# A change to a kernel

A Trainium2 kernel in raw Bass. Each change is traced through the code before it is run; then its result is given, and at the end why.

## The inputs

From the reference program:

~~~python
kernel_name = 'mk_seq_postln_d1_jaxref_r8_17b564'
~~~

The reference program's inputs, by name, type and shape:

~~~text
L0_attn_x: float32 [16, 512, 128]
L0_attn_Wz: float32 [128, 256]
L0_attn_Win: float32 [128, 648]
L0_attn_Wzg: float32 [256, 512]
L0_attn_Wout: float32 [512, 128]
L0_attn_dt_bias: float32 [8]
L0_attn_A_log: float32 [8]
L0_attn_D_param: float32 [8]
L0_ffn_P_w: float32 [64, 128]
L0_ffn_U1: float32 [12, 64]
L0_ffn_U2: float32 [12, 64]
L0_ffn_U3: float32 [12, 64]
L0_ffn_W1: float32 [12, 512, 128]
L0_ffn_W2: float32 [12, 128, 512]
L0_ffn_b2: float32 [12, 128]
~~~

## The kernel

This version passes the check below. Parts that the changes do not touch are left out, as marked.

~~~python
from contextlib import ExitStack
import numpy as np
import concourse.bass as bass
from concourse import mybir
F32 = mybir.dt.float32
F32R = mybir.dt.float32r
I32 = mybir.dt.int32
U32 = mybir.dt.uint32
ALU = mybir.AluOpType
ACT = mybir.ActivationFunctionType
AX = mybir.AxisListType
P = 128
D = 128
NB, T = 16, 512
NC = T // P
H, HD, NS = 8, 64, 64
NQ = H // 2
DI = H * HD
DZ = 2 * D
NK = DZ // P
E, TOPK = 12, 3
HID = 512
NH = HID // P
NG = E * D // T
EG = E // NG
NR = 3
WCOLS = 32
B2ROW = E * NC
LN_EPS = 1e-5
LOG_EXP = "natural_log_exp_and_others"
MIX_USES = (
# ... lines 32 to 39 left out
MIX_USE = {u[0]: n for n, u in enumerate(MIX_USES)}
NX = 2
class Batch:
    def __init__(self, reg, off):
        self.reg, self.off = reg, off
    def prev(self):
        return Batch(self.reg, self.off - 1)
# ... lines 47 to 54 left out
def layer_program(nc, x, Wz, Win, Wzg, Wout, dt_bias, A_log, D_param, P_w, U1T, U2T, U3T, W1T, W2T, b2, out):
    ctx = ExitStack()
    with ctx:
        def sb(name, shape, dt=F32):
            return ctx.enter_context(nc.sbuf_tensor(name, shape, dt))
# ... lines 60 to 70 left out
        ident = ident4[:, 0:P]
# ... lines 72 to 74 left out
        x_in = sb("x_in", [P, NC, D])
        xT = sb("xT", [P, T])
        xT_hi, xT_lo = sb("xT_hi", [P, T], F32R), sb("xT_lo", [P, T], F32R)
        BT, CT = sb("BT", [P, T]), sb("CT", [P, T])
# ... lines 79 to 81 left out
        Gh = [sb(f"Gh{n}", [P, NC, P]) for n in range(2)]
        Wt = sb("Wt", [P, 2, 2 * T])
        S, St = sb("S", [P, NC - 1, NQ * HD]), sb("St", [P, NQ * HD])
# ... lines 85 to 87 left out
        seg_b = [sb(f"seg_b{n}", [P, T]) for n in range(2)]
# ... lines 89 to 98 left out
        rows = sb("rows", [P, P])
        row_b = [sb(f"row_b{n}", [P, T]) for n in range(2)]
        dw_dram = nc.dram_tensor("dw_rows", (E, T), F32, kind="Internal").ap()
        dA_dram = nc.dram_tensor("dA_rows", (H, T), F32, kind="Internal").ap()
        cum_dram = nc.dram_tensor("cum_rows", (H, T), F32, kind="Internal").ap()
# ... lines 104 to 106 left out
        acc = sb("acc", [P, NC, D])
# ... lines 108 to 110 left out
        lg = fbuf[:, 3, 0:NC * NR * E].rearrange("p (g e) -> p g e", e=E)
# ... lines 112 to 118 left out
        xb = [ctx.enter_context(nc.psum_tensor(f"mix_bank{n}", [P, T], F32)) for n in range(NX)]
        hb = [ctx.enter_context(nc.psum_tensor(f"exp_bank{n}", [P, T], F32)) for n in range(NH)]
        rb = ctx.enter_context(nc.psum_tensor("turn_bank", [P, T], F32))
        unit = ctx.enter_context(nc.psum_tensor("unit_bank", [P, T], F32))
        prods = {}
        def product(name, n, step=1):
            prods[name] = Product(ctx.enter_context(nc.semaphore(name)), name, n, step)
        for name, n in dict(
            ps_xT=1, xT=1, xT_lo=1, ps_dtB=1, dt_raw=1, dt_v=15, dt_s=2, dt_q=1, a_split=1, ps_BC=1, BC=1,
            ps_z=NK, tanh=NK, silu=NK, silu_hi=NK, silu_lo=NK, ps_X=NC, Xd=NC, ps_zg=NQ, zg=NQ,
            ps_dA=1, dA=1, ecum=1, ps_G=1, Gm=1, ps_ends=1, ends=1, end_dt=1, Xde=NC - 1,
            ps_st=2, state=NC - 1, st_tmp=NC - 2, ctd=NQ, scan=H, G_dt=H, G_skip=H, W=H,
            ps_yq=NQ, gated=NQ, ps_out=1, v=1,
            ln1_v=7, ln1_s=2, x1=1, ps_x1T=1, x1T=1, ps_lg=1, lg=1, rt_v=8, rt_s=1, dw=1, ps_dwT=1, dwT=1,
            xw=E, xw_hi=E, xw_lo=E, ps_h=E - 1, ps_h_full=NH, gelu=NH,
            gelu_hi=NH, gelu_lo=NH // 2, gelu_lo_v=NH // 2, ps_b2=1, acc=1,
            ps_y=NC * NG, comb=NC * (E + 1), ln2_v=7, ln2_s=2, o=1,
        ).items():
            product(name, n)
        product("x_in", 1, 16)
        product("stored", 1, 16)
        product("dw_out", 1, 16)
        product("rates_out", 2, 16)
        for n in range(2):
            product(f"row_in{n}", E // 2, 16)
            product(f"seg_in{n}", H // 2, 16)
            product(f"ctd_in{n}", NQ, 16)
        sems = {n: ctx.enter_context(nc.semaphore("set_" + n)) for n in
                ("win", "wz", "wzg", "wbdt", "small", "decay_par", "ring0", "ring1", "ring2", "ring3",
                 "late0", "late1", "late2", "late3", "late4", "b2_in", "w_hi", "w_lo0", "w_lo1",
                 "ident", "masks", "cast", "chain", "alog", "neg_a", "ps_r", "router", "pad", "zero")}
        waited = {}
        def wait(eng, name, b, k=None):
            p = prods[name]
            v = b.off * p.n * p.step + (p.n if k is None else k) * p.step
            seen = waited.setdefault(id(eng), {})
            if (b.reg is None and v <= 0) or seen.get(name, -10**9) >= v:
                return
            seen[name] = v
            eng.wait_ge(p.sem, v if b.reg is None else b.reg * (p.n * p.step) + v)
            if eng is SP:
                alone(SP)
        def alone(eng):
            eng.nop(nofuse=True)
        def sig(name, ins):
            p = prods[name]
            p.done += 1
            ins.then_inc(p.sem, p.step)
        def link(eng, name, b, ins, count):
            count[0] += 1
            sig(name, ins)
            wait(eng, name, b, count[0])
        def mm3(ps, pairs, start=True, stop=True, before=lambda j: None):
            last = None
            n = len(pairs)
            for j, (s_hi, s_lo, m_hi, m_lo) in enumerate(pairs):
                before(j)
                nc.tensor.matmul(ps, s_hi, m_hi, start=start and j == 0, stop=False)
                nc.tensor.matmul(ps, s_hi, m_lo, start=False, stop=False)
                last = nc.tensor.matmul(ps, s_lo, m_hi, start=False, stop=stop and j == n - 1)
            return last
        def mix_bank(b, use):
            n = MIX_USE[use]
            if n >= NX:
                before, owner = n - NX, b
            else:
                before, owner = max(m for m in range(len(MIX_USES)) if m % NX == n), b.prev()
            name, reader, k = MIX_USES[before]
            wait(nc.tensor, reader, owner.prev() if name == "dwT" else owner, k)
            return xb[n % NX]
        def bank_of(use):
            return xb[MIX_USE[use] % NX]
        tok = lambda c: slice(c * P, (c + 1) * P)
        PE, DVE, AC, PO, SP = nc.tensor, nc.vector, nc.scalar, nc.gpsimd, nc.sync
        NCAST = 7
        mix_stage = Xd[:, :, :].rearrange("p c n -> p (c n)")
        st_win, st_wz = mix_stage[:, 0:648], mix_stage[:, 648:904]
        st_wzg = mix_stage[:, 904:904 + NK * DI].rearrange("p (k n) -> p k n", k=NK)
        def round_rest(n, src, hi, lo, scale=None):
            if scale is None:
                DVE.tensor_copy(hi, src).then_inc(sems["chain"], 1)
            DVE.wait_ge(sems["chain"], n)
            if scale is None:
                DVE.tensor_tensor(lo, src, hi.bitcast(F32), ALU.subtract).then_inc(sems["cast"], 1)
            else:
                DVE.scalar_tensor_tensor(lo, src, scale, hi.bitcast(F32), ALU.mult, ALU.subtract).then_inc(sems["cast"], 1)
        def setup(eng):
            if eng is SP:
                SP.dma_start(x_in[:, :, :], x[0].rearrange("(c p) d -> p c d", p=P)).then_inc(prods["x_in"].sem, 16)
                SP.dma_start(st_win, Win[:, :]).then_inc(sems["win"], 16)
                SP.dma_start(st_wz, Wz[:, :]).then_inc(sems["wz"], 16)
# ... lines 210 to 220 left out
            if eng is PO:
                PO.memset(ident4[:, :], 0.0).then_inc(sems["ident"], 1)
                PO.wait_ge(sems["ident"], 1)
                PO.affine_select(out=ident4[:, :], in_=ident4[:, :], compare_op=ALU.not_equal, fill=1.0, base=0,
                                 pattern=[[0, NC], [-1, P]], channel_multiplier=1).then_inc(sems["ident"], 1)
                PO.memset(wbdt[:, :], 0.0).then_inc(sems["pad"], 1)
                PO.memset(ut, 0.0).then_inc(sems["pad"], 1)
                PO.memset(b2_sb[:, :], 0.0).then_inc(sems["pad"], 1)
                PO.memset(rows[:, :], 0.0).then_inc(sems["pad"], 1)
                PO.memset(BT[:, :], 0.0).then_inc(sems["pad"], 1)
                PO.memset(cum_t[:, :], 0.0).then_inc(sems["pad"], 1)
# ... lines 232 to 246 left out
            if eng is PE:
                PE.wait_ge(sems["ident"], 2)
            if eng is AC:
                AC.wait_ge(sems["pad"], 6)
        def setup_z(eng):
# ... lines 252 to 255 left out
            if eng is PE:
                PE.wait_ge(sems["cast"], 1)
                PE.wait_ge(sems["wbdt"], 2)
        def setup_zg(eng):
            if eng is AC:
                AC.wait_ge(sems["wzg"], 16)
                AC.activation(wzg_hi[:, :, :], st_wzg, ACT.Copy, scale=0.5).then_inc(sems["chain"], 1)
            if eng is DVE:
                DVE.wait_ge(sems["masks"], 6)
                DVE.wait_ge(sems["ident"], 2)
                DVE.tensor_copy(strict_r[:, :], strict).then_inc(sems["cast"], 1)
                DVE.tensor_copy(iota_e[:, :], iota_i[:, :]).then_inc(sems["cast"], 1)
                DVE.tensor_copy(unit[:, :], ident4[:, :]).then_inc(sems["cast"], 1)
                round_rest(4, st_wzg, wzg_hi[:, :, :], wzg_lo[:, :, :], 0.5)
                DVE.wait_ge(sems["cast"], NCAST)
                DVE.wait_ge(sems["decay_par"], 48)
            if eng is PE:
                PE.wait_ge(sems["cast"], NCAST)
        NW, RING, LATE = 2 * E, 4, 5
        N1 = 14
        late_stage = [acc[:, :, :].rearrange("p c d -> p (c d)"), Gh[0][:, :, :].rearrange("p c t -> p (c t)"),
                      Gh[1][:, :, :].rearrange("p c t -> p (c t)"), seg_b[0][:, :], seg_b[1][:, :]]
        def w_tile(k):
            if k < E:
                return W1T[:, k, :], w1_hi[:, k, :], w1_lo[:, k, :]
            kc, g = divmod(k - E, NG)
            cols = slice(g * T, (g + 1) * T)
            return W2T[kc * P:(kc + 1) * P, cols], w2_hi[:, kc, cols], w2_lo[:, kc, cols]
        def w_stage(k):
            if k < N1:
                return fbuf[:, k % RING, :], sems[f"ring{k % RING}"], 16 * (k // RING + 1)
            return late_stage[(k - N1) % LATE], sems[f"late{(k - N1) % LATE}"], 16 * ((k - N1) // LATE + 1)
        def on_dve(k):
            return k < N1 and k % 2 == 1
        def rests(k):
            return (k + 1) // 2 if on_dve(k) else (k // 2 + 1 if k < N1 else k - N1 // 2 + 1)
        def load_w(eng, ks):
            for k in ks:
                at, landed, n = w_stage(k)
                if eng is SP:
                    old = k - RING if k < N1 else k - LATE
                    if old >= (0 if k < N1 else N1):
                        SP.wait_ge(sems["w_hi"], old + 1)
                        SP.wait_ge(sems["w_lo1" if on_dve(old) else "w_lo0"], rests(old))
                        SP.wait_ge(landed, n - 16)
                    SP.dma_start(at, w_tile(k)[0]).then_inc(landed, 16)
        def split_w(eng, ks):
            for k in ks:
                _, hi, lo = w_tile(k)
                at, landed, n = w_stage(k)
                if eng is AC:
                    AC.wait_ge(landed, n)
                    AC.copy(hi, at).then_inc(sems["w_hi"], 1)
                if eng is (DVE if on_dve(k) else PO):
                    eng.wait_ge(sems["w_hi"], k + 1)
                    eng.tensor_tensor(lo, at, hi.bitcast(F32), ALU.subtract).then_inc(sems["w_lo1" if on_dve(k) else "w_lo0"], 1)
                if k + RING < N1:
                    load_w(eng, [k + RING])
        def load_b2(eng):
            if eng is SP:
                for c in range(NC):
                    SP.dma_start(b2_sb[B2ROW + c:B2ROW + E * NC:NC, c, :], b2[:, :]).then_inc(sems["b2_in"], 16)
        def late_free(eng):
            if eng is SP:
                wait(SP, "W", Batch(None, 0))
                wait(SP, "scan", Batch(None, 0))
        def late_over(eng):
            if eng is SP:
                SP.wait_ge(sems["w_lo0"], rests(NW - 1))
        def first_weights_ready(eng):
            if eng in (PE, DVE, AC):
                eng.wait_ge(sems["w_lo0"], rests(N1 - 2))
                eng.wait_ge(sems["w_lo1"], rests(N1 - 1))
                eng.wait_ge(sems["w_hi"], N1)
        def second_weights_ready(eng):
            if eng is PE:
                PE.wait_ge(sems["b2_in"], 16 * NC)
            if eng in (PE, AC, DVE):
                eng.wait_ge(sems["w_lo0"], rests(NW - 1))
        def neg_a_ready(eng):
            if eng is AC:
                AC.wait_ge(sems["decay_par"], 48)
# ... lines 338 to 342 left out
                PO.wait_ge(sems["neg_a"], 1)
        def router_product(eng):
            if eng is PE:
                PE.wait_ge(sems["small"], 16 * 5)
                PE.wait_ge(sems["pad"], 6)
                PE.matmul(rb[:, 0:NR * E], pw, ut[:, 0:NR * E], start=True, stop=True).then_inc(sems["ps_r"], 1)
            if eng is DVE:
                DVE.wait_ge(sems["ps_r"], 1)
                DVE.tensor_copy(router[:, :], rb[:, 0:NR * E]).then_inc(sems["router"], 1)
        def mix_x(eng, b):
            if eng is PE:
                wait(PE, "x_in", b)
                ps = mix_bank(b, "xT")
                for c in range(NC):
                    last = PE.transpose(ps[:, tok(c)], x_in[:, c, :], ident[:, :])
                sig("ps_xT", last)
            if eng is AC:
                wait(AC, "ps_xT", b)
                wait(AC, "ps_yq", b.prev())
                AC.copy(xT_hi[:, :], bank_of("xT")[:, :])
                sig("xT", AC.copy(xT[:, :], bank_of("xT")[:, :]))
            if eng is DVE:
                wait(DVE, "xT", b)
                wait(DVE, "ps_yq", b.prev())
                sig("xT_lo", DVE.tensor_tensor(xT_lo[:, :], xT[:, :], xT_hi[:, :].bitcast(F32), ALU.subtract))
        def mix_dt(eng, b):
            if eng is PE:
                wait(PE, "xT", b)
                ps = mix_bank(b, "dtB")
                for c in range(NC):
                    last = PE.matmul(ps[:, c * P:c * P + NS + H], xT[:, tok(c)], wbdt[:, :], start=True, stop=True)
                sig("ps_dtB", last)
            ps = bank_of("dtB")[:, :].rearrange("p (c n) -> p c n", c=NC)
            e, u, den, one, m, q = (dt_s[:, n, :] for n in range(6))
            flat = delta[:, :, :].rearrange("p c h -> p (c h)")
            if eng is AC:
                wait(AC, "ps_dtB", b)
                wait(AC, "ps_st", b.prev())
                AC.copy(B_tok[:, :, :], ps[:, :, 0:NS])
                wait(AC, "G_dt", b.prev())
                sig("dt_raw", AC.copy(delta[:, :, :], ps[:, :, NS:NS + H]))
        def mix_step(eng, b):
# ... lines 385 to 395 left out
            if eng is PO:
# ... lines 397 to 423 left out
                sig("a_split", PO.tensor_tensor(a_lo[:, :, :], a, a_hi[:, :, :].bitcast(F32), ALU.subtract))
        def mix_bc(eng, b):
            if eng is PE:
                wait(PE, "xT_lo", b)
                ps = mix_bank(b, "BC")
                sig("ps_BC", mm3(ps[:, :], [(wbc_hi[:, :], wbc_lo[:, :], xT_hi[:, :], xT_lo[:, :])]))
            if eng is AC:
                wait(AC, "ps_BC", b)
                wait(AC, "ps_G", b.prev())
                wait(AC, "ctd", b.prev())
                AC.copy(BT[0:NS, :], bank_of("BC")[0:NS, :])
                AC.copy(CT[0:NS, :], bank_of("BC")[NS:2 * NS, :])
                sig("BC", AC.copy(CT[NS:2 * NS, :], bank_of("BC")[NS:2 * NS, :]))
        def mix_load_next(eng, b):
            if eng is SP:
                wait(SP, "ps_xT", b)
                wait(SP, "x1", b)
                sig("x_in", SP.dma_start(x_in[:, :, :], x_rows(Batch(b.reg, b.off + 1))))
        def x_rows(b):
            return x[b.index()].rearrange("(c p) d -> p c d", p=P) if b.reg is None else \
                x[bass.ds(b.index(), 1), :, :].rearrange("o (c p) d -> p (o c) d", p=P)
        def out_rows(b):
            return out[b.index()].rearrange("(c p) d -> p c d", p=P) if b.reg is None else \
                out[bass.ds(b.index(), 1), :, :].rearrange("o (c p) d -> p (o c) d", p=P)
        def mix_z(eng, b):
            for k in range(NK):
                if eng is PE:
                    wait(PE, "xT_lo", b)
                    ps = mix_bank(b, f"z{k}")
                    w = slice(k * P, (k + 1) * P)
                    sig("ps_z", mm3(ps[:, :], [(wz_hi[:, w], wz_lo[:, w], xT_hi[:, :], xT_lo[:, :])]))
                if eng is AC:
                    wait(AC, "ps_z", b, k + 1)
                    wait(AC, "ps_yq", b.prev())
                    sig("tanh", AC.activation(silu[:, k, :], bank_of(f"z{k}")[:, :], ACT.Tanh, scale=0.5))
                if eng is DVE:
                    wait(DVE, "tanh", b, k + 1)
                    sig("silu", DVE.scalar_tensor_tensor(silu[:, k, :], silu[:, k, :], 1.0, bank_of(f"z{k}")[:, :],
                                                         ALU.add, ALU.mult))
        def mix_silu_split(eng, b):
            for k in range(NK):
                if eng is AC:
                    wait(AC, "silu", b, k + 1)
                    wait(AC, "ps_y", b.prev().prev())
                    sig("silu_hi", AC.copy(sp_hi[:, k, :], silu[:, k, :]))
                if eng is PO:
                    wait(PO, "silu_hi", b, k + 1)
                    sig("silu_lo", PO.tensor_tensor(sp_lo[:, k, :], silu[:, k, :], sp_hi[:, k, :].bitcast(F32),
                                                    ALU.subtract))
        def mix_X(eng, b, cs):
            for c in cs:
                if eng is PE:
                    ps = mix_bank(b, f"X{c}")
                    sig("ps_X", mm3(ps[:, :], [(xT_hi[:, tok(c)], xT_lo[:, tok(c)], wx_hi[:, :], wx_lo[:, :])]))
                if eng is DVE:
                    wait(DVE, "ps_X", b, c + 1)
                    wait(DVE, "ps_yq", b.prev())
                    sig("Xd", DVE.tensor_copy(Xd[:, c, :], bank_of(f"X{c}")[:, :]))
        def mix_zg(eng, b):
            for q in range(NQ):
                if eng is PE:
                    wait(PE, "silu_lo", b)
                    ps = mix_bank(b, f"zg{q}")
                    w = slice(q * P, (q + 1) * P)
                    sig("ps_zg", mm3(ps[:, :], [(wzg_hi[:, k, w], wzg_lo[:, k, w], sp_hi[:, k, :], sp_lo[:, k, :])
                                                for k in range(NK)]))
                if eng is AC:
                    wait(AC, "ps_zg", b, q + 1)
                    wait(AC, "ps_out", b.prev())
                    sig("zg", AC.copy(zg[:, q, :], bank_of(f"zg{q}")[:, :]))
        R1 = slice(0, H * NC)
        def mix_rates(eng, b):
            if eng is PE:
                wait(PE, "a_split", b)
                ps = mix_bank(b, "rates")
                sig("ps_dA", PE.transpose(ps[R1, 0:P], a_rows[:, :, :].rearrange("p h c -> p (h c)"), ident[:, :]))
            if eng is AC:
                wait(AC, "ps_ends", b)
                wait(AC, "ecum", b.prev())
                wait(AC, "rates_out", b.prev())
                sig("dA", AC.activation(dA_t[R1, :], bank_of("rates")[R1, 0:P], ACT.Exp))
            if eng is DVE:
                wait(DVE, "dA", b)
                wait(DVE, "rates_out", b.prev())
                sig("ecum", DVE.tensor_tensor_scan(cum_t[R1, :], dA_t[R1, :], upper[R1, P - 1:P].to_broadcast([H * NC, P]),
                                                   1.0, ALU.mult, ALU.mult))
            if eng is SP:
                wait(SP, "dA", b)
                wait(SP, "scan", b.prev())
                sig("rates_out", SP.dma_start(dA_dram.rearrange("h (c t) -> (h c) t", t=P)[:, 1:P], dA_t[R1, 1:P]))
                wait(SP, "ecum", b)
                wait(SP, "ctd", b.prev())
                sig("rates_out", SP.dma_start(cum_dram.rearrange("h (c t) -> (h c) t", t=P), cum_t[R1, :]))
                wait(SP, "rates_out", b)
                seg_row(b, 0)
                seg_row(b, 1)
                start_row(b, 0)
                start_row(b, 1)
        def seg_row(b, h):
            sig(f"seg_in{h % 2}", SP.dma_start(seg_b[h % 2][:, :], dA_dram[h].partition_broadcast(P)))
        def start_row(b, q):
            wait(SP, "ps_yq", b if q >= 2 else b.prev(), q - 1 if q >= 2 else None)
            for j in range(2):
                sig(f"ctd_in{q % 2}", SP.dma_start(ctd[j * NS:(j + 1) * NS, q % 2, :],
                                                   cum_dram[2 * q + j, P:T].partition_broadcast(NS)))
        def mix_scores(eng, b):
            if eng is PE:
                wait(PE, "BC", b)
                ps = mix_bank(b, "G")
                for c in range(NC):
                    last = PE.matmul(ps[:, tok(c)], BT[:, tok(c)], CT[:, tok(c)], start=True, stop=True)
                sig("ps_G", last)
            if eng is AC:
                wait(AC, "ps_G", b)
                wait(AC, "G_dt", b.prev())
                sig("Gm", AC.copy(Gm[:, :, :].rearrange("p c t -> p (c t)"), bank_of("G")[:, :]))
        def mix_ends(eng, b):
            if eng is PE:
                wait(PE, "a_split", b)
# ... lines 543 to 570 left out
        def mix_states(eng, b):
            N = NQ * HD
            place = (("st01", 0, 1), ("st01", N, 1), ("st2", 0, 2))
            if eng is PE:
                for c, (use, at, _) in enumerate(place):
                    if c != 1:
                        wait(PE, "Xde", b, 2 if c == 0 else 3)
                        ps = mix_bank(b, use)
                    xv = Xde[:, c, :].rearrange("p (q j n) -> p j q n", j=2, n=HD)
                    for j in range(2):
                        last = PE.matmul(ps[j * NS:(j + 1) * NS, at:at + N].rearrange("p (q n) -> p q n", n=HD),
                                         B_tok[:, c, :], xv[:, j], start=True, stop=True)
                    if c > 0:
                        sig("ps_st", last)
            if eng is DVE:
                for c, (use, at, k) in enumerate(place):
                    ps = bank_of(use)[:, at:at + N]
                    wait(DVE, "ps_st", b, k)
                    wait(DVE, "ps_yq", b.prev())
                    if c == 0:
                        sig("state", DVE.tensor_copy(S[:, 0, :], ps))
                    else:
                        wait(DVE, "state", b, c)
                        sig("st_tmp", DVE.tensor_tensor(
                            St[:, :].rearrange("p (q n) -> p q n", n=HD), S[:, c - 1, :].rearrange("p (q n) -> p q n", n=HD),
                            total[:, c * NQ:(c + 1) * NQ].unsqueeze(2).to_broadcast([P, NQ, HD]), ALU.mult))
                        wait(DVE, "st_tmp", b, c)
                        sig("state", DVE.tensor_tensor(S[:, c, :], St[:, :], ps, ALU.add))
        def mix_score_step(eng, b, h):
            G = Gh[h % 2]
            if eng is AC:
                wait(AC, "Gm", b)
                if h >= 2:
                    wait(AC, "W", b, h - 1)
                else:
                    wait(AC, "W", b.prev())
                for c in range(NC):
                    last = AC.activation(G[:, c, :], Gm[:, c, :], ACT.Copy, scale=delta[:, c, h:h + 1])
                sig("G_dt", last)
        def mix_score_skip(eng, b, h):
            G = Gh[h % 2]
            if eng is DVE:
                wait(DVE, "G_dt", b, h + 1)
                flat = G[:, :, :].rearrange("p c t -> p (c t)")
                sig("G_skip", DVE.scalar_tensor_tensor(flat, unit[:, :], d_b[:, h:h + 1], flat, ALU.mult, ALU.add))
        def mix_decay(eng, b, h):
            q, j = divmod(h, 2)
            W = Wt[:, q % 2, j * T:(j + 1) * T]
            if eng is DVE:
                wait(DVE, f"seg_in{h % 2}", b, h // 2 + 1)
                wait(DVE, "ps_st", b)
                if q >= 2:
                    wait(DVE, "ps_yq", b, q - 1)
                sig("scan", DVE.tensor_tensor_scan(W, seg_b[h % 2][:, :], unit[:, :], 0.0, ALU.mult, ALU.add))
            if eng is SP and h + 2 < H:
                wait(SP, "scan", b, h + 1)
                seg_row(b, h + 2)
            if eng is PO:
                wait(PO, "scan", b, h + 1)
                wait(PO, "G_skip", b, h + 1)
                sig("W", PO.tensor_tensor(W, W, Gh[h % 2][:, :, :].rearrange("p c t -> p (c t)"), ALU.mult))
# ... lines 632 to 686 left out
        def norm_root(eng, b, pre):
            veps, lnv, r0 = (nrm[:, k, :] for k in range(3))
            if eng is AC:
                wait(AC, pre + "_v", b, 3)
                sig(pre + "_s", AC.activation(lnv, veps, ACT.Ln))
                wait(AC, pre + "_s", b, 1)
                sig(pre + "_s", AC.activation(r0, lnv, ACT.Exp, scale=-0.5))
# ... lines 694 to 701 left out
                link(DVE, pre + "_v", b, DVE.tensor_scalar(t0, t1, -0.5, 1.5, ALU.mult, ALU.add), n)
                link(DVE, pre + "_v", b, DVE.tensor_tensor(rstd, r0, t0, ALU.mult), n)
                before_write()
                for c in range(NC):
                    last = DVE.tensor_scalar(dst[:, c, :], src[:, c, :], mv[:, c, 0:1], rstd[:, c:c + 1],
                                             ALU.subtract, ALU.mult)
                sig(done, last)
                wait(DVE, done, b)
        def route_norm(eng, b):
            if eng is DVE:
                wait(DVE, "v", b)
            norm_stats(eng, b, "ln1", x_in)
            if eng is AC:
                AC.preload_act_table_set(LOG_EXP)
            norm_root(eng, b, "ln1")
            norm_apply(eng, b, "ln1", x_in, x1, "x1", lambda: wait(DVE, "acc", b.prev()))
        def route_transpose(eng, b):
            if eng is PE:
                wait(PE, "x1", b)
                wait(PE, "acc", b.prev())
                for c in range(NC):
                    last = PE.transpose(rb[:, tok(c)], x1[:, c, :], ident[:, :])
                sig("ps_x1T", last)
            if eng is AC:
                wait(AC, "ps_x1T", b)
                wait(AC, "ps_lg", b.prev())
                sig("x1T", AC.copy(x1T, rb[:, :]))
        def route_logits(eng, b):
            if eng is PE:
                wait(PE, "x1T", b)
                ps = mix_bank(b, "lg")
                for c in range(NC):
                    last = PE.matmul(ps[:, c * P:c * P + NR * E], x1T[:, tok(c)], router[:, :], start=True, stop=True)
                sig("ps_lg", last)
            if eng is AC:
                wait(AC, "ps_lg", b)
                wait(AC, "gelu_hi", b.prev())
                wait(AC, "gelu_lo", b.prev())
                wait(AC, "gelu_lo_v", b.prev())
                sig("lg", AC.copy(lg[:, :, :].rearrange("p (c r) e -> p c (r e)", c=NC),
                                  bank_of("lg")[:, :].rearrange("p (c n) -> p c n", c=NC)[:, :, 0:NR * E]))
        def route_weights(eng, b):
            NGR = NC * NR
            wide3 = [P, NGR, E]
            if eng is DVE:
                n = [0]
                wait(DVE, "lg", b)
                wait(DVE, "gelu_lo", b.prev())
                alone(DVE)
                for g in range(NGR):
                    last = DVE.max(mx[:, g, :], lg[:, g, :])
                link(DVE, "rt_v", b, last, n)
                alone(DVE)
                for g in range(NGR):
                    last = DVE.max_index(ix[:, g, :], mx[:, g, :], lg[:, g, :])
                link(DVE, "rt_v", b, last, n)
                link(DVE, "rt_v", b, DVE.tensor_tensor(lg[:, :, :], lg[:, :, :], mx[:, :, 0:1].to_broadcast(wide3),
                                                       ALU.subtract), n)
                for k in range(TOPK):
                    last = DVE.tensor_tensor(hot[:, k, :, :], iota_e[:, :].unsqueeze(1).to_broadcast(wide3),
                                             ix[:, :, k:k + 1].to_broadcast(wide3), ALU.is_equal)
                link(DVE, "rt_v", b, last, n)
                link(DVE, "rt_v", b, DVE.tensor_tensor(hot[:, 0], hot[:, 0], hot[:, 1], ALU.add), n)
                link(DVE, "rt_v", b, DVE.tensor_tensor(hot[:, 0], hot[:, 0], hot[:, 2], ALU.add), n)
                wait(DVE, "rt_s", b)
                link(DVE, "rt_v", b, DVE.tensor_tensor(lg[:, :, :], lg[:, :, :], hot[:, 0], ALU.mult), n)
                link(DVE, "rt_v", b, DVE.tensor_reduce(ssum[:, :], lg[:, :, :], AX.X, ALU.add), n)
                wait(DVE, "ps_dwT", b.prev())
                sig("dw", DVE.reciprocal(srec[:, :], ssum[:, :]))
                wait(DVE, "dw", b)
                lv = lg[:, :, :].rearrange("p (c r) e -> p c r e", c=NC)
                rv = srec[:, :].rearrange("p (c r) -> p c r", c=NC)
                cols = dwpad[:, :, :].rearrange("p e c -> p c e")
                for r, dst in ((0, cols[:, :, 0:E]), (1, dw2_new[:, :, :]), (2, cols[:, :, E:2 * E])):
                    last = DVE.tensor_tensor(dst, lv[:, :, r, :], rv[:, :, r:r + 1].to_broadcast([P, NC, E]), ALU.mult)
                sig("dwr", last)
            if eng is AC:
                wait(AC, "rt_v", b, 3)
                sig("rt_s", AC.activation(lg[:, :, :], lg[:, :, :], ACT.Exp))
        def route_rows(eng, b):
            if eng is PE:
                wait(PE, "lg", b)
                wait(PE, "dwr", b)
                alone(PE)
                ps = mix_bank(Batch(b.reg, b.off + 1), "dwT")
                alone(PE)
                sig("ps_dwT", PE.transpose(ps[:, 0:P], dwpad[:, :, :].rearrange("p e c -> p (e c)"), ident[:, :]))
            if eng is AC:
                wait(AC, "ps_dwT", b)
                wait(AC, "ps_b2", b.prev())
                wait(AC, "dw_out", b.prev())
                sig("dwT", AC.copy(rows[:, :], bank_of("dwT")[:, 0:P]))
            if eng is SP:
                wait(SP, "dwT", b)
                wait(SP, "xw", b.prev())
                sig("dw_out", SP.dma_start(dw_dram.rearrange("e (c t) -> (e c) t", t=P), rows[0:E * NC, :]))
                wait(SP, "dw_out", b)
                expert_weight(b, 0)
                expert_weight(b, 1)
        def expert_weight(b, e):
            sig(f"row_in{e % 2}", SP.dma_start(row_b[e % 2][:, :], dw_dram[e].partition_broadcast(P)))
        def expert_prep(eng, b, e):
            expert_row(eng, b, e)
            expert_split(eng, b, e)
        def expert_row(eng, b, e):
            if eng is DVE:
# ... lines 808 to 812 left out
                sig("xw", DVE.tensor_tensor(wide[e % 2], rb[:, :], row_b[e % 2][:, :], ALU.mult))
            if eng is SP and e + 2 < E:
                wait(SP, "xw", b, e + 1)
                expert_weight(b, e + 2)
        def expert_split(eng, b, e):
            at = (e + 2) % NH
            if eng is AC:
                wait(AC, "xw", b, e + 1)
                wait(AC, "ps_y", b.prev())
                if e >= 4:
                    wait(AC, "ps_h", b, e - 3)
                elif e >= 2 and (b.reg is not None or b.off < NB - 1):
                    wait(AC, "ps_zg", Batch(b.reg, b.off + 1))
                sig("xw_hi", AC.copy(sp_hi[:, at, :], wide[e % 2]))
            if eng is PO:
                wait(PO, "xw_hi", b, e + 1)
                sig("xw_lo", PO.tensor_tensor(sp_lo[:, at, :], wide[e % 2], sp_hi[:, at, :].bitcast(F32), ALU.subtract))
        def expert_in(eng, b, e):
            if eng is PE:
                at = (e + 2) % NH
                if e == 0:
                    wait(PE, "comb", b.prev())
                wait(PE, "xw_lo", b, e + 1)
                for hc in range(NH):
                    w = slice(hc * P, (hc + 1) * P)
                    last = mm3(hb[hc][:, :], [(w1_hi[:, e, w], w1_lo[:, e, w], sp_hi[:, at, :], sp_lo[:, at, :])],
                               start=(e == 0), stop=(e == E - 1))
                    if e == E - 1:
                        sig("ps_h_full", last)
                if e < E - 1:
                    sig("ps_h", last)
# ... lines 844 to 866 left out
        def expert_b2(eng, b):
            if eng is PE:
                wait(PE, "dwT", b)
                wait(PE, "xw", b)
                sig("ps_b2", PE.matmul(rb[:, :], rows[:, :], b2_sb[:, :, :].rearrange("p c d -> p (c d)"), start=True, stop=True))
            if eng is DVE:
# ... lines 873 to 875 left out
                sig("acc", DVE.tensor_tensor(acc[:, :, :], rb[:, :].rearrange("p (c d) -> p c d", c=NC), x1, ALU.add))
                wait(DVE, "acc", b)
        def expert_out(eng, b, c, gs=range(NG)):
            per = E + 1
# ... lines 880 to 905 left out
            if eng is DVE and NG - 1 in gs:
                wait(DVE, "comb", b, (c + 1) * per - 1)
                sig("comb", DVE.tensor_tensor(acc[:, c, :], acc[:, c, :], acc_odd[:, :], ALU.add))
                wait(DVE, "comb", b, (c + 1) * per)
        def expert_norm_stats(eng, b):
            if eng is DVE:
                wait(DVE, "comb", b)
            norm_stats(eng, b, "ln2", acc)
        def expert_norm(eng, b):
            norm_apply(eng, b, "ln2", acc, acc, "o", lambda: None)
            store(eng, b)
        def store(eng, b):
            if eng is SP:
                wait(SP, "o", b)
                sig("stored", SP.dma_start(out_rows(b), acc[:, :, :]))
        def experts(eng, b, es, ahead):
            for e in es:
                while ahead[0] <= min(e + 2, E - 1):
                    expert_prep(eng, b, ahead[0])
                    ahead[0] += 1
                expert_in(eng, b, e)
        def body(eng, b, front_next, norm_before=True):
            p, nxt = b.prev(), Batch(b.reg, b.off + 1)
            ahead = [4]
            expert_split(eng, p, 0)
            mix_scores(eng, b)
            mix_silu_split(eng, b)
            mix_rates(eng, b)
            mix_ends(eng, b)
            expert_prep(eng, p, 1)
            expert_in(eng, p, 0)
            mix_X(eng, b, [2])
            if norm_before:
                expert_norm_stats(eng, p.prev())
            mix_zg(eng, b)
            mix_X(eng, b, [3])
            if norm_before:
                norm_root(eng, p.prev(), "ln2")
            expert_prep(eng, p, 2)
            expert_in(eng, p, 1)
            expert_prep(eng, p, 3)
            mix_states(eng, b)
            mix_score_step(eng, b, 0)
            experts(eng, p, [2], ahead)
            mix_score_skip(eng, b, 0)
            mix_decay(eng, b, 0)
            mix_score_step(eng, b, 1)
            e = 3
            for q in range(NQ):
                mix_from_start(eng, b, q)
                experts(eng, p, [e], ahead)
                mix_score_skip(eng, b, 2 * q + 1)
                mix_decay(eng, b, 2 * q + 1)
                if q < NQ - 1:
                    mix_score_step(eng, b, 2 * q + 2)
                if q > 0:
                    mix_y(eng, b, q - 1)
                experts(eng, p, [e + 1], ahead)
                if q == NQ - 1 and norm_before:
                    expert_norm(eng, p.prev())
                e += 2
                if q < NQ - 1:
                    mix_score_skip(eng, b, 2 * q + 2)
                    mix_decay(eng, b, 2 * q + 2)
                    mix_score_step(eng, b, 2 * q + 3)
            experts(eng, p, range(e, E), ahead)
            mix_y(eng, b, NQ - 1)
# ... lines 973 to 990 left out
            if front_next:
                mix_bc(eng, nxt)
                mix_dt(eng, nxt)
            expert_out(eng, p, 3, range(0, 1))
            if front_next:
                mix_z(eng, nxt)
                mix_step(eng, nxt)
            expert_out(eng, p, 3, range(1, NG - 1))
            expert_row(eng, b, 0)
            if front_next:
                mix_X(eng, nxt, [0, 1])
            expert_out(eng, p, 3, range(NG - 1, NG))
        def mixer_alone(eng, b):
            mix_x(eng, b)
            setup_z(eng)
            neg_a_ready(eng)
            mix_bc(eng, b)
            mix_dt(eng, b)
            if eng is PE:
                PE.wait_ge(sems["cast"], 3)
            mix_z(eng, b)
            mix_step(eng, b)
            setup_zg(eng)
            mix_silu_split(eng, b)
            mix_X(eng, b, range(2))
            mix_scores(eng, b)
            if eng is PE:
                PE.wait_ge(sems["masks"], 6)
                PE.wait_ge(sems["cast"], NCAST)
            if eng in (SP, DVE):
                eng.wait_ge(sems["zero"], 16)
            mix_rates(eng, b)
            mix_ends(eng, b)
            mix_X(eng, b, [2])
            split_w(eng, range(0, 4))
            mix_zg(eng, b)
            mix_X(eng, b, [3])
            router_product(eng)
            split_w(eng, range(4, 8))
            mix_states(eng, b)
            mix_score_step(eng, b, 0)
            mix_score_skip(eng, b, 0)
            mix_decay(eng, b, 0)
            mix_score_step(eng, b, 1)
            k = 8
            for q in range(NQ):
                mix_from_start(eng, b, q)
                mix_score_skip(eng, b, 2 * q + 1)
                mix_decay(eng, b, 2 * q + 1)
                if q < NQ - 1:
                    mix_score_step(eng, b, 2 * q + 2)
                    split_w(eng, range(k, k + 2))
                    k += 2
                    mix_score_skip(eng, b, 2 * q + 2)
                    mix_decay(eng, b, 2 * q + 2)
                    mix_score_step(eng, b, 2 * q + 3)
                mix_y(eng, b, q)
            load_w(eng, [N1])
            late_free(eng)
            load_w(eng, range(N1 + 1, N1 + LATE))
            load_b2(eng)
            mix_out(eng, b)
            if eng is PE:
                PE.wait_ge(sems["router"], 1)
            first_weights_ready(eng)
            route_norm(eng, b)
            mix_load_next(eng, b)
            split_w(eng, range(N1, N1 + LATE))
            route_transpose(eng, b)
            route_logits(eng, b)
            load_w(eng, range(N1 + LATE, NW))
            split_w(eng, range(N1 + LATE, NW))
            nxt = Batch(None, 1)
            mix_x(eng, nxt)
            route_weights(eng, b)
            route_rows(eng, b)
            mix_bc(eng, nxt)
            mix_dt(eng, nxt)
            mix_z(eng, nxt)
            mix_step(eng, nxt)
            expert_row(eng, b, 0)
            mix_X(eng, nxt, [0, 1])
        def mixture_alone(eng, b):
            ahead = [4]
            expert_split(eng, b, 0)
            expert_prep(eng, b, 1)
            expert_in(eng, b, 0)
            expert_prep(eng, b, 2)
            expert_in(eng, b, 1)
            expert_prep(eng, b, 3)
            experts(eng, b, [2, 3], ahead)
# ... lines 1082 to 1097 left out
        def program(eng):
# ... lines 1099 to 1108 left out
            if eng is SP:
                wait(SP, "stored", Batch(None, NB - 1))
        product("dwr", 1)
        block = ctx.enter_context(nc.Block())
# ... lines 1113 to 1130 left out
def kernel(L0_attn_x, L0_attn_Wz, L0_attn_Win, L0_attn_Wzg, L0_attn_Wout, L0_attn_dt_bias, L0_attn_A_log,
# ... lines 1132 to 1145 left out
    aps = [nc.dram_tensor("in_" + k, v.shape, mybir.dt.from_np(v.dtype), kind="ExternalInput").ap() for k, v in arrays.items()]
    res = nc.dram_tensor("result", (NB, T, D), F32, kind="ExternalOutput").ap()
# ... lines 1148 to 1151 left out
~~~

## The check

Each version is built for the chip and then run in the instruction-level simulator with its race detector on. The run must end, and the outputs must be finite and agree with the reference within bounds. A version can fail by a data race, a semaphore race, a deadlock, NaN or inf, wrong values, a read of memory that it has not written, or a refusal by the build. The simulator fills memory that was never written with NaN and refuses most reads of bytes that still belong to an earlier tile.

## Change 1, to the kernel above

~~~diff
--- before.py
+++ after.py
@@ -145,7 +145,7 @@
             product(f"ctd_in{n}", NQ, 16)
         sems = {n: ctx.enter_context(nc.semaphore("set_" + n)) for n in
                 ("win", "wz", "wzg", "wbdt", "small", "decay_par", "ring0", "ring1", "ring2", "ring3",
-                 "late0", "late1", "late2", "late3", "late4", "b2_in", "w_hi", "w_lo0", "w_lo1",
+                 "late0", "late1", "late2", "late3", "late4", "b2_in", "x_first", "w_hi", "w_lo0", "w_lo1",
                  "ident", "masks", "cast", "chain", "alog", "neg_a", "ps_r", "router", "pad", "zero")}
         waited = {}
         def wait(eng, name, b, k=None):
@@ -184,8 +184,14 @@
             else:
                 before, owner = max(m for m in range(len(MIX_USES)) if m % NX == n), b.prev()
             name, reader, k = MIX_USES[before]
-            wait(nc.tensor, reader, owner.prev() if name == "dwT" else owner, k)
+            if name == "dwT":
+                owner = owner.prev()
+                if owner.reg is None and owner.off == 0:
+                    name, reader, k = MIX_USES[MIX_USE["lg"] - NX]
+            wait(nc.tensor, reader, owner, k)
             return xb[n % NX]
+        def first(b):
+            return b.reg is None and b.off == 0
         def bank_of(use):
             return xb[MIX_USE[use] % NX]
         tok = lambda c: slice(c * P, (c + 1) * P)
@@ -269,12 +275,12 @@
                 round_rest(4, st_wzg, wzg_hi[:, :, :], wzg_lo[:, :, :], 0.5)
                 DVE.wait_ge(sems["cast"], NCAST)
                 DVE.wait_ge(sems["decay_par"], 48)
-            if eng is PE:
-                PE.wait_ge(sems["cast"], NCAST)
-        NW, RING, LATE = 2 * E, 4, 5
-        N1 = 14
-        late_stage = [acc[:, :, :].rearrange("p c d -> p (c d)"), Gh[0][:, :, :].rearrange("p c t -> p (c t)"),
-                      Gh[1][:, :, :].rearrange("p c t -> p (c t)"), seg_b[0][:, :], seg_b[1][:, :]]
+        NW, RING, LATE = 2 * E, 4, 4
+        N1, NV = 16, 8
+        late_slot = (0, 1, 2, 3, 0, 1, 4, 0)
+        late_stage = [Gh[0][:, :, :].rearrange("p c t -> p (c t)"),
+                      Gh[1][:, :, :].rearrange("p c t -> p (c t)"), seg_b[0][:, :], seg_b[1][:, :],
+                      acc[:, :, :].rearrange("p c d -> p (c d)")]
         def w_tile(k):
             if k < E:
                 return W1T[:, k, :], w1_hi[:, k, :], w1_lo[:, k, :]
@@ -284,17 +290,23 @@
         def w_stage(k):
             if k < N1:
                 return fbuf[:, k % RING, :], sems[f"ring{k % RING}"], 16 * (k // RING + 1)
-            return late_stage[(k - N1) % LATE], sems[f"late{(k - N1) % LATE}"], 16 * ((k - N1) // LATE + 1)
+            slot = late_slot[k - N1]
+            return late_stage[slot], sems[f"late{slot}"], 16 * late_slot[:k - N1 + 1].count(slot)
+        def w_before(k):
+            if k < N1:
+                return k - RING
+            same = [j for j in range(N1, k) if late_slot[j - N1] == late_slot[k - N1]]
+            return same[-1] if same else -1
         def on_dve(k):
-            return k < N1 and k % 2 == 1
+            return k < NV and k % 2 == 1
         def rests(k):
-            return (k + 1) // 2 if on_dve(k) else (k // 2 + 1 if k < N1 else k - N1 // 2 + 1)
+            return (k + 1) // 2 if on_dve(k) else (k // 2 + 1 if k < NV else k - NV // 2 + 1)
         def load_w(eng, ks):
             for k in ks:
                 at, landed, n = w_stage(k)
                 if eng is SP:
-                    old = k - RING if k < N1 else k - LATE
-                    if old >= (0 if k < N1 else N1):
+                    old = w_before(k)
+                    if old >= 0:
                         SP.wait_ge(sems["w_hi"], old + 1)
                         SP.wait_ge(sems["w_lo1" if on_dve(old) else "w_lo0"], rests(old))
                         SP.wait_ge(landed, n - 16)
@@ -321,11 +333,11 @@
                 wait(SP, "scan", Batch(None, 0))
         def late_over(eng):
             if eng is SP:
-                SP.wait_ge(sems["w_lo0"], rests(NW - 1))
+                SP.wait_ge(sems["w_lo0"], rests(N1 + LATE - 1))
         def first_weights_ready(eng):
             if eng in (PE, DVE, AC):
-                eng.wait_ge(sems["w_lo0"], rests(N1 - 2))
-                eng.wait_ge(sems["w_lo1"], rests(N1 - 1))
+                eng.wait_ge(sems["w_lo0"], rests(N1 - 1))
+                eng.wait_ge(sems["w_lo1"], rests(NV - 1))
                 eng.wait_ge(sems["w_hi"], N1)
         def second_weights_ready(eng):
             if eng is PE:
@@ -349,12 +361,16 @@
             if eng is DVE:
                 DVE.wait_ge(sems["ps_r"], 1)
                 DVE.tensor_copy(router[:, :], rb[:, 0:NR * E]).then_inc(sems["router"], 1)
-        def mix_x(eng, b):
-            if eng is PE:
-                wait(PE, "x_in", b)
+        def mix_x(eng, b, early=False):
+            if eng is PE:
+                if early:
+                    PE.wait_ge(sems["x_first"], 16)
+                else:
+                    wait(PE, "x_in", b)
+                xs = acc if early else x_in
                 ps = mix_bank(b, "xT")
                 for c in range(NC):
-                    last = PE.transpose(ps[:, tok(c)], x_in[:, c, :], ident[:, :])
+                    last = PE.transpose(ps[:, tok(c)], xs[:, c, :], ident[:, :])
                 sig("ps_xT", last)
             if eng is AC:
                 wait(AC, "ps_xT", b)
@@ -708,12 +724,16 @@
                 sig(done, last)
                 wait(DVE, done, b)
         def route_norm(eng, b):
+            route_stats(eng, b)
+            route_scale(eng, b)
+        def route_stats(eng, b):
             if eng is DVE:
                 wait(DVE, "v", b)
             norm_stats(eng, b, "ln1", x_in)
             if eng is AC:
                 AC.preload_act_table_set(LOG_EXP)
             norm_root(eng, b, "ln1")
+        def route_scale(eng, b):
             norm_apply(eng, b, "ln1", x_in, x1, "x1", lambda: wait(DVE, "acc", b.prev()))
         def route_transpose(eng, b):
             if eng is PE:
@@ -729,7 +749,7 @@
         def route_logits(eng, b):
             if eng is PE:
                 wait(PE, "x1T", b)
-                ps = mix_bank(b, "lg")
+                ps = hb[0] if first(b) else mix_bank(b, "lg")
                 for c in range(NC):
                     last = PE.matmul(ps[:, c * P:c * P + NR * E], x1T[:, tok(c)], router[:, :], start=True, stop=True)
                 sig("ps_lg", last)
@@ -739,7 +759,7 @@
                 wait(AC, "gelu_lo", b.prev())
                 wait(AC, "gelu_lo_v", b.prev())
                 sig("lg", AC.copy(lg[:, :, :].rearrange("p (c r) e -> p c (r e)", c=NC),
-                                  bank_of("lg")[:, :].rearrange("p (c n) -> p c n", c=NC)[:, :, 0:NR * E]))
+                                  (hb[0] if first(b) else bank_of("lg"))[:, :].rearrange("p (c n) -> p c n", c=NC)[:, :, 0:NR * E]))
         def route_weights(eng, b):
             NGR = NC * NR
             wide3 = [P, NGR, E]
@@ -783,14 +803,14 @@
                 wait(PE, "lg", b)
                 wait(PE, "dwr", b)
                 alone(PE)
-                ps = mix_bank(Batch(b.reg, b.off + 1), "dwT")
+                ps = hb[1] if first(b) else mix_bank(Batch(b.reg, b.off + 1), "dwT")
                 alone(PE)
                 sig("ps_dwT", PE.transpose(ps[:, 0:P], dwpad[:, :, :].rearrange("p e c -> p (e c)"), ident[:, :]))
             if eng is AC:
                 wait(AC, "ps_dwT", b)
                 wait(AC, "ps_b2", b.prev())
                 wait(AC, "dw_out", b.prev())
-                sig("dwT", AC.copy(rows[:, :], bank_of("dwT")[:, 0:P]))
+                sig("dwT", AC.copy(rows[:, :], (hb[1] if first(b) else bank_of("dwT"))[:, 0:P]))
             if eng is SP:
                 wait(SP, "dwT", b)
                 wait(SP, "xw", b.prev())
@@ -927,24 +947,30 @@
         def body(eng, b, front_next, norm_before=True):
             p, nxt = b.prev(), Batch(b.reg, b.off + 1)
             ahead = [4]
-            expert_split(eng, p, 0)
-            mix_scores(eng, b)
-            mix_silu_split(eng, b)
-            mix_rates(eng, b)
-            mix_ends(eng, b)
+            if norm_before:
+                expert_split(eng, p, 0)
+                mix_scores(eng, b)
+                mix_silu_split(eng, b)
+                mix_rates(eng, b)
+                mix_ends(eng, b)
+            elif eng is PE:
+                wait(PE, "lg", p)
+                wait(PE, "dwT", p)
+            if not norm_before and eng is AC:
+                AC.wait_ge(sems["w_lo0"], rests(NW - 1))
             expert_prep(eng, p, 1)
             expert_in(eng, p, 0)
-            mix_X(eng, b, [2])
             if norm_before:
+                mix_X(eng, b, [2])
                 expert_norm_stats(eng, p.prev())
-            mix_zg(eng, b)
-            mix_X(eng, b, [3])
-            if norm_before:
+                mix_zg(eng, b)
+                mix_X(eng, b, [3])
                 norm_root(eng, p.prev(), "ln2")
             expert_prep(eng, p, 2)
             expert_in(eng, p, 1)
             expert_prep(eng, p, 3)
-            mix_states(eng, b)
+            if norm_before:
+                mix_states(eng, b)
             mix_score_step(eng, b, 0)
             experts(eng, p, [2], ahead)
             mix_score_skip(eng, b, 0)
@@ -1009,11 +1035,12 @@
             if eng is PE:
                 PE.wait_ge(sems["cast"], 3)
             mix_z(eng, b)
+            setup_zg(eng)
             mix_step(eng, b)
-            setup_zg(eng)
             mix_silu_split(eng, b)
             mix_X(eng, b, range(2))
             mix_scores(eng, b)
+            split_w(eng, range(0, 2))
             if eng is PE:
                 PE.wait_ge(sems["masks"], 6)
                 PE.wait_ge(sems["cast"], NCAST)
@@ -1022,16 +1049,17 @@
             mix_rates(eng, b)
             mix_ends(eng, b)
             mix_X(eng, b, [2])
-            split_w(eng, range(0, 4))
+            split_w(eng, range(2, 4))
             mix_zg(eng, b)
             mix_X(eng, b, [3])
             router_product(eng)
-            split_w(eng, range(4, 8))
+            mix_score_step(eng, b, 0)
+            mix_score_step(eng, b, 1)
             mix_states(eng, b)
-            mix_score_step(eng, b, 0)
             mix_score_skip(eng, b, 0)
             mix_decay(eng, b, 0)
-            mix_score_step(eng, b, 1)
+            split_w(eng, range(4, 8))
+            nxt = Batch(None, 1)
             k = 8
             for q in range(NQ):
                 mix_from_start(eng, b, q)
@@ -1044,32 +1072,55 @@
                     mix_score_skip(eng, b, 2 * q + 2)
                     mix_decay(eng, b, 2 * q + 2)
                     mix_score_step(eng, b, 2 * q + 3)
+                else:
+                    split_w(eng, range(k, N1))
                 mix_y(eng, b, q)
-            load_w(eng, [N1])
+            if eng is SP:
+                SP.dma_start(acc[:, :, :], x_rows(nxt)).then_inc(sems["x_first"], 16)
             late_free(eng)
-            load_w(eng, range(N1 + 1, N1 + LATE))
+            load_w(eng, range(N1, N1 + LATE))
             load_b2(eng)
             mix_out(eng, b)
             if eng is PE:
                 PE.wait_ge(sems["router"], 1)
             first_weights_ready(eng)
-            route_norm(eng, b)
+            if eng is not DVE:
+                mix_x(eng, nxt, True)
+            route_stats(eng, b)
+            if eng is DVE:
+                mix_x(eng, nxt, True)
+            mix_bc(eng, nxt)
+            mix_dt(eng, nxt)
+            route_scale(eng, b)
             mix_load_next(eng, b)
-            split_w(eng, range(N1, N1 + LATE))
             route_transpose(eng, b)
             route_logits(eng, b)
-            load_w(eng, range(N1 + LATE, NW))
-            split_w(eng, range(N1 + LATE, NW))
-            nxt = Batch(None, 1)
-            mix_x(eng, nxt)
+            split_w(eng, range(N1, N1 + LATE))
+            if eng is SP:
+                wait(SP, "ps_xT", nxt)
+            load_w(eng, range(N1 + LATE, NW - 1))
+            if eng is not DVE:
+                mix_z(eng, nxt)
             route_weights(eng, b)
             route_rows(eng, b)
-            mix_bc(eng, nxt)
-            mix_dt(eng, nxt)
-            mix_z(eng, nxt)
+            if eng is DVE:
+                mix_z(eng, nxt)
             mix_step(eng, nxt)
+            mix_silu_split(eng, nxt)
+            mix_X(eng, nxt, [0, 1])
+            mix_scores(eng, nxt)
+            late_over(eng)
+            mix_rates(eng, nxt)
+            mix_ends(eng, nxt)
+            mix_X(eng, nxt, [2])
             expert_row(eng, b, 0)
-            mix_X(eng, nxt, [0, 1])
+            expert_split(eng, b, 0)
+            mix_zg(eng, nxt)
+            mix_X(eng, nxt, [3])
+            split_w(eng, range(N1 + LATE, NW - 1))
+            mix_states(eng, nxt)
+            load_w(eng, [NW - 1])
+            split_w(eng, [NW - 1])
         def mixture_alone(eng, b):
             ahead = [4]
             expert_split(eng, b, 0)
~~~

### Trace

1. Hunks in the diff's order.
   - `sems` gains `x_first`.
   - `mix_bank`: a `dwT` predecessor belonging to batch 0 is replaced by the use at `MIX_USE["lg"] - NX`. `first(b)` is new.
   - `setup_zg`: PE's `cast` wait is removed.
   - Weight staging: N1 14 to 16, new NV=8, LATE 5 to 4, `late_slot` added, `acc` moved to slot 4.
   - `w_before`, `on_dve`, `rests` and the load wait change.
   - `late_over` and `first_weights_ready` get new thresholds.
   - `mix_x(early)` reads `acc` instead of `x_in`.
   - `route_norm` is split into stats and scale.
   - Batch 0's `lg` and `dwT` products move to hb[0] and hb[1].
   - `body` with `norm_before` false drops parts of batch 1's mixer and adds PE and AC waits.
   - `mixer_alone` is reordered and takes those parts over.

2. Weight counts. For k=0..7, odd k goes to DVE: `w_lo1` reaches 4, and `rests(7)=(7+1)//2=4`. Even k goes to PO: `rests(6)=4`. From k=8, `rests(8)=8-4+1=5`, `rests(15)=12`, `rests(19)=16`, `rests(23)=20`. PO splits 4+16=20 tiles, so every constant can be reached and is the exact PO count. `first_weights_ready` asks for 12, 4 and `w_hi` 16, which covers all of `fbuf` before AC writes `lg`.

3. Are all tiles split once and loaded first? Splits run 0-1, 2-3, 4-7, 8-9, 10-11, 12-13, then `else: split_w(eng, range(k, N1))` gives 14-15. Ring loads `k + RING < N1` come from k=0..11 and give tiles 4..15. Late tiles are 16-19, 20-22 and 23. The initial load of 0..3 is in left-out setup lines, which the diff does not touch.

4. Late slots: 16→0, 17→1, 18→2, 19→3, 20→0, 21→1, 22→4, 23→0. Thresholds are late0 16/32/48, late1 16/32, late4 16. Loading 23 has `w_before`=20: `w_hi`≥21, `w_lo0`≥17, landed≥32. Loading 22 has no earlier weight tile in `acc`, but x was put there. SP runs `wait(SP, "ps_xT", nxt)` first, and that transpose set follows `PE.wait_ge(sems["x_first"], 16)`. Both the x write and its read are therefore ordered before the reload.

5. Gh and seg_b reuse. `late_free` waits for all W and scan of batch 0 before loads 16-19. `seg_b` is rewritten by `mix_rates(nxt)` on SP, after `late_over` at 16, which includes PO's split of 19. AC wrote `w_hi` for those tiles before PO could proceed. `Gh[0]` and `Gh[1]` are next written by `mix_score_step` in `body`; the added AC wait on 20 precedes it.

6. Removed PE wait on `cast`. PE now reaches `mix_X(range(2))` with only `cast`≥3. NCAST is 7. `setup_zg` supplies four of these (strict, iota, unit and the rest of `wzg`), so the first three are made before it, and the chain number 4 there agrees with three earlier splits. `wzg` and the strict mask are first needed after the retained `PE.wait_ge(sems["cast"], NCAST)`.

7. Could AC's chain increment in the moved `setup_zg` meet an earlier DVE wait on chain 1..3? AC issues it after `mix_z`, whose `ps_z` came from PE after `cast`≥3. Those casts follow the chain waits, so no overlap is possible. `Xd` over `st_wzg`: DVE waits chain 4 and its own casts before `mix_X` writes.

8. Mix banks. The table is partly hidden. The replacement in `mix_bank` fits a table in which `lg` precedes `dwT` in its bank: batch 0 no longer places either there, so the next use must await the reader two places before `lg`. For batch 0 itself the owner has off -1 and its wait count is not positive. `xT` of batch 1 takes its predecessor from batch 0; PE issues it before `lg`, so it must not depend on `lg`. The printed replacement points to the other bank for `lg`, but the table lines are left out.

9. hb[0] and hb[1]. AC reads them for `lg` and `dwT`. Experts then overwrite them in `expert_in(p, 0)`. `body` adds PE waits for `lg` and `dwT` of p, before that call. The banks stay eight: 2+4+1+1. Both operands are TensorE writes and ScalarE reads, legal in PSUM.

10. DVE against the others around `mix_x`. PE waits `x_first`, transposes from `acc`; AC copies, then does the ln1 root, waiting `ln1_v` 3. DVE does stats first, then `xT_lo`. DVE's stats wait for `v`, already issued. PE's `mix_bc` waits `xT_lo`, and AC copies BC after the root. No cycle.

11. DVE against the others around `mix_z`. AC's tanh waits `ps_z` only; PE's z banks wait for earlier readers. DVE meanwhile waits `lg` and `rt_s`. AC reaches the Exp after tanh 2, without needing silu. PE's `route_rows` needs `dwr`, which DVE makes before silu. PE's next `mix_X` then waits for readers of z. This closes.

12. sp buffers. silu uses slots 0 and 1; expert 0 uses slot 2. Experts 2 and 3 take slots 0 and 1, and wait `ps_zg` of batch 1, now already in `mixer_alone`. `body` drops exactly split 0, scores, silu split, rates, ends, X2, zg, X3 and states; each appears once in `mixer_alone` for `nxt`. Product counts stay equal.

13. `x_in` of batch 1. `mix_load_next` still loads it after x1(0), but PE no longer waits for it: `if early: PE.wait_ge(sems["x_first"], 16)`. DVE later uses `x_in` in batch 1's residual and in `norm_stats(eng, b, "ln1", x_in)`. Formerly PE's wait reached DVE through the product chain. A direct `x_in` wait in `mix_out` would order this, but its lines are left out and unchanged. The printed code often relies on indirect order (`silu_lo` waits only `silu_hi`), so this is a possible exposure, left open here. If nothing else orders it, the race is on `x_in` in SBUF.

14. `acc` as staging and as result: `expert_b2` writes it after `ps_b2`, issued by PE behind the early transposes, and matmuls complete in program order, as the Trainium skill's TensorE page states. Its order behind PO's read of tile 22 rests on `second_weights_ready`, which names DVE; its call is left out.

15. Forecast. Counts, slots, banks and queue orders close on the printed lines. The riskiest access is batch 1's `x_in`, whose former indirect wait is gone. Since no printed line shows a failure, a pass is slightly more likely, with a data race as the main alternative.

Verdict before the run: it passes the check (chance of passing: 57 in 100).

### Result

The version passed the check.

## Why change 1 passed

A near version failed with a data race:

~~~text
RaceCondition: Single-core race (core 0)
READ(seg_b0) without proper synchronization with prior op WRITE(seg_b0) that updates seg_in0 to 80, but this READ only waited on seg_in0 >= 64. The prior op is SDMA packets on HWDGE queue of SP (qSPDynamicHW) engines 0,1,2,3,4,5,6,7,8,9,10,11,12,13,14,15 (#66 on engine 0).
Prior Instruction I-210 :  SP DMACopy out=[dt.float32@seg_b0_set:[[512, 128], [1, 512]]] in=[dt.float32@dA_rows_set:[[0, 128], [1, 512]]] queue=qSPDynamicHW mode=Copy oob_is_err=True cce_op=AluOpType.bypass single_packet=False ant_dge_precooked=True  update:S[seg_in0]+=16
[cut]
~~~

From that version to this one (the hunks that bear on the fault; 3 others are left out):

~~~diff
--- before.py
+++ after.py
@@ -278,6 +278,8 @@
         NW, RING, LATE = 2 * E, 4, 4
         N1, NV = 16, 8
+        late_slot = (0, 1, 2, 3, 0, 1, 4, 0)
         late_stage = [Gh[0][:, :, :].rearrange("p c t -> p (c t)"),
-                      Gh[1][:, :, :].rearrange("p c t -> p (c t)"), seg_b[0][:, :], seg_b[1][:, :]]
+                      Gh[1][:, :, :].rearrange("p c t -> p (c t)"), seg_b[0][:, :], seg_b[1][:, :],
+                      acc[:, :, :].rearrange("p c d -> p (c d)")]
         def w_tile(k):
             if k < E:
@@ -289,5 +291,11 @@
             if k < N1:
                 return fbuf[:, k % RING, :], sems[f"ring{k % RING}"], 16 * (k // RING + 1)
-            return late_stage[(k - N1) % LATE], sems[f"late{(k - N1) % LATE}"], 16 * ((k - N1) // LATE + 1)
+            slot = late_slot[k - N1]
+            return late_stage[slot], sems[f"late{slot}"], 16 * late_slot[:k - N1 + 1].count(slot)
+        def w_before(k):
+            if k < N1:
+                return k - RING
+            same = [j for j in range(N1, k) if late_slot[j - N1] == late_slot[k - N1]]
+            return same[-1] if same else -1
         def on_dve(k):
             return k < NV and k % 2 == 1
@@ -326,5 +334,5 @@
         def late_over(eng):
             if eng is SP:
-                SP.wait_ge(sems["w_lo0"], rests(NW - 1))
+                SP.wait_ge(sems["w_lo0"], rests(N1 + LATE - 1))
         def first_weights_ready(eng):
             if eng in (PE, DVE, AC):
@@ -1087,5 +1097,7 @@
             route_logits(eng, b)
             split_w(eng, range(N1, N1 + LATE))
-            load_w(eng, range(N1 + LATE, NW))
+            if eng is SP:
+                wait(SP, "ps_xT", nxt)
+            load_w(eng, range(N1 + LATE, NW - 1))
             if eng is not DVE:
                 mix_z(eng, nxt)
@@ -1098,4 +1110,5 @@
             mix_X(eng, nxt, [0, 1])
             mix_scores(eng, nxt)
+            late_over(eng)
             mix_rates(eng, nxt)
             mix_ends(eng, nxt)
@@ -1105,6 +1118,8 @@
             mix_zg(eng, nxt)
             mix_X(eng, nxt, [3])
-            split_w(eng, range(N1 + LATE, NW))
+            split_w(eng, range(N1 + LATE, NW - 1))
             mix_states(eng, nxt)
+            load_w(eng, [NW - 1])
+            split_w(eng, [NW - 1])
         def mixture_alone(eng, b):
             ahead = [4]
~~~

The place most easily broken is `seg_b[0]`. It stages late weight tiles, and `mix_rates(eng, nxt)` now runs inside `mixer_alone`, where `seg_row(b, 0)` refills it for batch 1.

`late_slot = (0, 1, 2, 3, 0, 1, 4, 0)` gives the `seg_b` buffers only tiles 18 and 19. The added `late_over(eng)`, just before `mix_rates`, makes SP wait for `w_lo0` at `rests(N1 + LATE - 1)` = 16, PO's split of tile 19. That split follows AC's copy through `w_hi`, so all staging reads are over.

In the near version `(k - N1) % LATE` put tile 22 in `seg_b[0]` (6 % 4 = 2). No `late_over` stood between its load and `mix_rates`, and its split came after `mix_X(eng, nxt, [3])`. Batch 0 brings `seg_in0` to 4 × 16 = 64, so the write reaching 80 is batch 1's first `seg_row`, I-210. The read that had waited only for 64 is likely the split of tile 22 by AC or PO; the message does not name it. Now tile 22 goes to `acc` and tile 23 to `Gh[0]`.

The deciding rule comes from the code and the message: a DMA refill must be ordered with every read of the old bytes.

On a chip. No chip run of this version is shown, and a pass in the simulator leaves that open.

The trace in hindsight. Step 5 decided it: `late_over` at 16 covers tile 19, the last tile staged in `seg_b`. Step 4 supplies the slots.

Step 12 is false in a detail: "each appears once in `mixer_alone` for `nxt`". Eight of the nine dropped calls do; the ninth is `expert_split(eng, b, 0)`, for batch 0.

Step 14 passed over a printed link: AC waits for `rests(NW - 1)` = 20 in `body` before expert 1's `xw_hi`, and PO's `xw_lo` and PE's `expert_in` follow. Where `expert_b2` is called is left out.

Step 8 rested on the hidden `MIX_USES` table and step 13 on the hidden `mix_out`. The pass shows, for the simulator only, that neither place led to a fault; it does not show what those lines hold.

To carry over. When work that refills a buffer by DMA is moved earlier, list every temporary tenant of that buffer and check that the issuing queue waits for the last tenant's final read.
